# Node-phase matmul operands hT and wn widened to all 128 partitions, with setup zero-fill and reordered setup waits

A Trainium2 kernel in raw Bass, reviewed for correctness before it was run.

## The reference

~~~python
import numpy as np
import jax
import jax.numpy as jnp
def _softmax(x, axis=-1):
    return jax.nn.softmax(x, axis=axis)
def _gelu(x):
    return jax.nn.gelu(x, approximate=True)
def _silu(x):
    return jax.nn.silu(x)
def _sigmoid(x):
    return jax.nn.sigmoid(x)
def _layernorm(x, axis=-1, eps=1e-05):
    m = jnp.mean(x, axis=axis, keepdims=True)
    v = jnp.var(x, axis=axis, keepdims=True)
    return (x - m) / jnp.sqrt(v + eps)
def _scatter_add(tgt, idx, src, axis=0):
    return tgt.at[idx].add(src)
def _segment_sum(src, seg, n):
    return jax.ops.segment_sum(src, seg, n)
kernel_name = 'mk_gnn_preln_d2_gnn_r8_2914dc'
def setup_inputs(seed: int=0):
    np.random.seed(seed)
    _w = jnp.asarray
    def _rec_inputs():
        import jax
        import jax.numpy as jnp
        _gk = jax.random.key(seed)
        x = -0.0005121 + 1.001 * jax.random.normal(jax.random.fold_in(_gk, 1), (6250, 64), jnp.float32)
        _s = jax.random.randint(jax.random.fold_in(_gk, 2), (100000,), 0, 6250, jnp.int32)
        _d = jax.random.randint(jax.random.fold_in(_gk, 3), (100000,), 0, 6250, jnp.int32)
        _loop = jnp.arange(6250, dtype=jnp.int32)
        src = jnp.concatenate([_s, _d, _loop])
        dst = jnp.concatenate([_d, _s, _loop])
        _o = jnp.argsort(dst, stable=True)
        src = src[_o]
        dst = dst[_o]
        edge_attr_16 = 0.000254156 + 0.999948 * jax.random.normal(jax.random.fold_in(_gk, 11), (206250, 16), jnp.float32)
        edge_attr_32 = -5.3897e-05 + 0.999841 * jax.random.normal(jax.random.fold_in(_gk, 12), (206250, 32), jnp.float32)
        return (x, src, dst, edge_attr_16, edge_attr_32)
    x, src, dst, edge_attr_16, edge_attr_32 = _rec_inputs()
    def _L0_gnn_setup():
        import jax, jax.numpy as jnp
        import numpy as np
        N, E = (6250, 100000)
        IN_DIM, EDGE_DIM, OUT_DIM = (64, 16, 64)
        key = jax.random.key(seed)
        k1, k2, k3, k4, k5, k6, k7 = jax.random.split(key, 7)
        x = jax.random.normal(k1, (N, IN_DIM), dtype=jnp.float32)
        edge_index = jax.random.randint(k2, (2, E), 0, N, dtype=jnp.int64)
        edge_attr = jax.random.normal(k3, (E, EDGE_DIM), dtype=jnp.float32)
        s1 = 1.0 / np.sqrt(IN_DIM + EDGE_DIM)
        W1 = jax.random.uniform(k4, (IN_DIM + EDGE_DIM, OUT_DIM), jnp.float32, -s1, s1)
        b1 = jax.random.uniform(k5, (OUT_DIM,), jnp.float32, -s1, s1)
        s2 = 1.0 / np.sqrt(IN_DIM)
        Wres = jax.random.uniform(k6, (IN_DIM, OUT_DIM), jnp.float32, -s2, s2)
        bres = jax.random.uniform(k7, (OUT_DIM,), jnp.float32, -s2, s2)
        return {'x': x, 'edge_index': edge_index, 'edge_attr': edge_attr, 'W1': W1, 'b1': b1, 'Wres': Wres, 'bres': bres}
    _L0_gnn_all = _L0_gnn_setup()
    _L0_gnn_in = {k: v for k, v in _L0_gnn_all.items() if k in ('W1', 'b1', 'Wres', 'bres')}
    del _L0_gnn_all
    def _L1_gnn_setup():
        import jax, jax.numpy as jnp
        import numpy as np
        N = 6250
        E = 100000
        DIN = 64
        DE = 32
        HID = 32
        DOUT = 64
        def _lin_init(key, fan_in, fan_out):
            return jax.random.normal(key, (fan_in, fan_out), dtype=jnp.float32) / np.sqrt(fan_in)
        def _transformer_conv(x, src, dst, eattr, Wq, bq, Wk, bk, Wv, bv, We, Ws, bs, H, C, concat):
            n = x.shape[0]
            q = (x @ Wq + bq).reshape(n, H, C)
            k = (x @ Wk + bk).reshape(n, H, C)
            v = (x @ Wv + bv).reshape(n, H, C)
            e = (eattr @ We).reshape(-1, H, C)
            kj = k[src] + e
            alpha = jnp.sum(q[dst] * kj, axis=-1) / jnp.sqrt(jnp.float32(C))
            m = jax.ops.segment_max(alpha, dst, num_segments=n)
            a = jnp.exp(alpha - m[dst])
            s = jax.ops.segment_sum(a, dst, num_segments=n)
            a = a / (s[dst] + 1e-16)
            vj = v[src] + e
            out = jax.ops.segment_sum(a[..., None] * vj, dst, num_segments=n)
            out = out.reshape(n, H * C) if concat else jnp.mean(out, axis=1)
            return out + x @ Ws + bs
        key = jax.random.key(seed)
        ks = list(jax.random.split(key, 64))
        inp = {}
        inp['x'] = jax.random.normal(ks[0], (N, DIN), dtype=jnp.float32)
        inp['edge_attr'] = jax.random.normal(ks[1], (E, DE), dtype=jnp.float32)
        inp['edge_index'] = jax.random.randint(ks[2], (2, E), 0, N, dtype=jnp.int32)
        dims = [(DIN, 2, HID, 2 * HID), (2 * HID, 2, HID, 2 * HID), (2 * HID, 1, DOUT, DOUT)]
        ki = 3
        for l, (din, H, C, dskip) in enumerate(dims):
            HC = H * C
            inp[f'Wq{l}'] = _lin_init(ks[ki], din, HC)
            ki += 1
            inp[f'bq{l}'] = jnp.zeros((HC,), jnp.float32)
            inp[f'Wk{l}'] = _lin_init(ks[ki], din, HC)
            ki += 1
            inp[f'bk{l}'] = jnp.zeros((HC,), jnp.float32)
            inp[f'Wv{l}'] = _lin_init(ks[ki], din, HC)
            ki += 1
            inp[f'bv{l}'] = jnp.zeros((HC,), jnp.float32)
            inp[f'We{l}'] = _lin_init(ks[ki], DE, HC)
            ki += 1
            inp[f'Ws{l}'] = _lin_init(ks[ki], din, dskip)
            ki += 1
            inp[f'bs{l}'] = jnp.zeros((dskip,), jnp.float32)
        inp['prelu_a'] = jnp.asarray(0.25, dtype=jnp.float32)
        return inp
    _L1_gnn_all = _L1_gnn_setup()
    _L1_gnn_in = {k: v for k, v in _L1_gnn_all.items() if k in ('Wq0', 'bq0', 'Wk0', 'bk0', 'Wv0', 'bv0', 'We0', 'Ws0', 'bs0', 'Wq1', 'bq1', 'Wk1', 'bk1', 'Wv1', 'bv1', 'We1', 'Ws1', 'bs1', 'Wq2', 'bq2', 'Wk2', 'bk2', 'Wv2', 'bv2', 'We2', 'Ws2', 'bs2', 'prelu_a')}
    del _L1_gnn_all
    return {'x': x, 'src': src, 'dst': dst, 'edge_attr_16': edge_attr_16, 'edge_attr_32': edge_attr_32, 'L0_gnn_W1': _L0_gnn_in['W1'], 'L0_gnn_b1': _L0_gnn_in['b1'], 'L0_gnn_Wres': _L0_gnn_in['Wres'], 'L0_gnn_bres': _L0_gnn_in['bres'], 'L1_gnn_Wq0': _L1_gnn_in['Wq0'], 'L1_gnn_bq0': _L1_gnn_in['bq0'], 'L1_gnn_Wk0': _L1_gnn_in['Wk0'], 'L1_gnn_bk0': _L1_gnn_in['bk0'], 'L1_gnn_Wv0': _L1_gnn_in['Wv0'], 'L1_gnn_bv0': _L1_gnn_in['bv0'], 'L1_gnn_We0': _L1_gnn_in['We0'], 'L1_gnn_Ws0': _L1_gnn_in['Ws0'], 'L1_gnn_bs0': _L1_gnn_in['bs0'], 'L1_gnn_Wq1': _L1_gnn_in['Wq1'], 'L1_gnn_bq1': _L1_gnn_in['bq1'], 'L1_gnn_Wk1': _L1_gnn_in['Wk1'], 'L1_gnn_bk1': _L1_gnn_in['bk1'], 'L1_gnn_Wv1': _L1_gnn_in['Wv1'], 'L1_gnn_bv1': _L1_gnn_in['bv1'], 'L1_gnn_We1': _L1_gnn_in['We1'], 'L1_gnn_Ws1': _L1_gnn_in['Ws1'], 'L1_gnn_bs1': _L1_gnn_in['bs1'], 'L1_gnn_Wq2': _L1_gnn_in['Wq2'], 'L1_gnn_bq2': _L1_gnn_in['bq2'], 'L1_gnn_Wk2': _L1_gnn_in['Wk2'], 'L1_gnn_bk2': _L1_gnn_in['bk2'], 'L1_gnn_Wv2': _L1_gnn_in['Wv2'], 'L1_gnn_bv2': _L1_gnn_in['bv2'], 'L1_gnn_We2': _L1_gnn_in['We2'], 'L1_gnn_Ws2': _L1_gnn_in['Ws2'], 'L1_gnn_bs2': _L1_gnn_in['bs2'], 'L1_gnn_prelu_a': _L1_gnn_in['prelu_a']}
def reference(x, src, dst, edge_attr_16, edge_attr_32, L0_gnn_W1, L0_gnn_b1, L0_gnn_Wres, L0_gnn_bres, L1_gnn_Wq0, L1_gnn_bq0, L1_gnn_Wk0, L1_gnn_bk0, L1_gnn_Wv0, L1_gnn_bv0, L1_gnn_We0, L1_gnn_Ws0, L1_gnn_bs0, L1_gnn_Wq1, L1_gnn_bq1, L1_gnn_Wk1, L1_gnn_bk1, L1_gnn_Wv1, L1_gnn_bv1, L1_gnn_We1, L1_gnn_Ws1, L1_gnn_bs1, L1_gnn_Wq2, L1_gnn_bq2, L1_gnn_Wk2, L1_gnn_bk2, L1_gnn_Wv2, L1_gnn_bv2, L1_gnn_We2, L1_gnn_Ws2, L1_gnn_bs2, L1_gnn_prelu_a):
    import jax
    import jax.numpy as jnp
    def _L0_gnn_ref(x, edge_index, edge_attr, W1, b1, Wres, bres):
        import jax, jax.numpy as jnp
        import numpy as np
        N, E = (6250, 100000)
        IN_DIM, EDGE_DIM, OUT_DIM = (64, 16, 64)
        dst = edge_index[1]
        x_i = x[dst]
        msg_in = jnp.concatenate([x_i, edge_attr], axis=-1)
        msg = jax.nn.relu(msg_in @ W1 + b1)
        summed = jax.ops.segment_sum(msg, dst, num_segments=N)
        count = jax.ops.segment_sum(jnp.ones((msg.shape[0],), msg.dtype), dst, num_segments=N)
        aggr = summed / jnp.maximum(count, 1.0)[:, None]
        res = x @ Wres + bres
        return jax.nn.relu(aggr + res)
    def _L1_gnn_ref(x, edge_attr, edge_index, Wq0, bq0, Wk0, bk0, Wv0, bv0, We0, Ws0, bs0, Wq1, bq1, Wk1, bk1, Wv1, bv1, We1, Ws1, bs1, Wq2, bq2, Wk2, bk2, Wv2, bv2, We2, Ws2, bs2, prelu_a):
        import jax, jax.numpy as jnp
        import numpy as np
        N = 6250
        E = 100000
        DIN = 64
        DE = 32
        HID = 32
        DOUT = 64
        def _lin_init(key, fan_in, fan_out):
            return jax.random.normal(key, (fan_in, fan_out), dtype=jnp.float32) / np.sqrt(fan_in)
        def _transformer_conv(x, src, dst, eattr, Wq, bq, Wk, bk, Wv, bv, We, Ws, bs, H, C, concat):
            n = x.shape[0]
            q = (x @ Wq + bq).reshape(n, H, C)
            k = (x @ Wk + bk).reshape(n, H, C)
            v = (x @ Wv + bv).reshape(n, H, C)
            e = (eattr @ We).reshape(-1, H, C)
            kj = k[src] + e
            alpha = jnp.sum(q[dst] * kj, axis=-1) / jnp.sqrt(jnp.float32(C))
            m = jax.ops.segment_max(alpha, dst, num_segments=n)
            a = jnp.exp(alpha - m[dst])
            s = jax.ops.segment_sum(a, dst, num_segments=n)
            a = a / (s[dst] + 1e-16)
            vj = v[src] + e
            out = jax.ops.segment_sum(a[..., None] * vj, dst, num_segments=n)
            out = out.reshape(n, H * C) if concat else jnp.mean(out, axis=1)
            return out + x @ Ws + bs
        src, dst = (edge_index[0], edge_index[1])
        h = _transformer_conv(x, src, dst, edge_attr, Wq0, bq0, Wk0, bk0, Wv0, bv0, We0, Ws0, bs0, 2, HID, True)
        h = jnp.where(h >= 0, h, prelu_a * h)
        h = _transformer_conv(h, src, dst, edge_attr, Wq1, bq1, Wk1, bk1, Wv1, bv1, We1, Ws1, bs1, 2, HID, True)
        h = jnp.where(h >= 0, h, prelu_a * h)
        h = _transformer_conv(h, src, dst, edge_attr, Wq2, bq2, Wk2, bk2, Wv2, bv2, We2, Ws2, bs2, 1, DOUT, False)
        return h
    edge_index = jnp.stack([src, dst])
    h = jnp.maximum(_layernorm(x, axis=-1), 0.0)
    x = x + _L0_gnn_ref(h, edge_index, edge_attr_16, L0_gnn_W1, L0_gnn_b1, L0_gnn_Wres, L0_gnn_bres)
    h = jnp.maximum(_layernorm(x, axis=-1), 0.0)
    x = x + _L1_gnn_ref(h, edge_attr_32, edge_index, L1_gnn_Wq0, L1_gnn_bq0, L1_gnn_Wk0, L1_gnn_bk0, L1_gnn_Wv0, L1_gnn_bv0, L1_gnn_We0, L1_gnn_Ws0, L1_gnn_bs0, L1_gnn_Wq1, L1_gnn_bq1, L1_gnn_Wk1, L1_gnn_bk1, L1_gnn_Wv1, L1_gnn_bv1, L1_gnn_We1, L1_gnn_Ws1, L1_gnn_bs1, L1_gnn_Wq2, L1_gnn_bq2, L1_gnn_Wk2, L1_gnn_bk2, L1_gnn_Wv2, L1_gnn_bv2, L1_gnn_We2, L1_gnn_Ws2, L1_gnn_bs2, L1_gnn_prelu_a)
    return x
_drawn_inputs = setup_inputs
def setup_inputs(seed=0):
    import zlib
    import numpy as np
    out = dict(_drawn_inputs(seed))
    spreads = {'L1_gnn_bq0': (0.0, 0.517),
     'L1_gnn_bk0': (0.0, 0.8),
     'L1_gnn_bv0': (0.0, 0.1),
     'L1_gnn_bs0': (0.0, 0.1),
     'L1_gnn_bq1': (0.0, 0.3),
     'L1_gnn_bk1': (0.0, 0.8),
     'L1_gnn_bv1': (0.0, 0.1),
     'L1_gnn_bs1': (0.0, 0.1),
     'L1_gnn_bq2': (0.0, 0.339),
     'L1_gnn_bk2': (0.0, 0.8),
     'L1_gnn_bv2': (0.0, 0.1),
     'L1_gnn_bs2': (0.0, 0.1)}
    factors = {'edge_attr_16': 2.794}
    for name, (base, spread) in spreads.items():
        noise = np.random.default_rng([zlib.crc32(name.encode()), seed]).standard_normal(out[name].shape)
        drawn = base * np.exp(spread * noise) if base else spread * noise
        out[name] = jnp.asarray(drawn.astype(out[name].dtype))
    for name, factor in factors.items():
        out[name] = (out[name] * factor).astype(out[name].dtype)
    return out
~~~

## The kernel before

This version passed the check below.

Parts that the change does not touch are left out, as marked.

~~~python
import numpy as np
from contextlib import ExitStack
import concourse.bass as bass
from concourse import mybir
F32 = mybir.dt.float32
I32 = mybir.dt.int32
I16 = mybir.dt.int16
BF16 = mybir.dt.bfloat16
ALU = mybir.AluOpType
ACT = mybir.ActivationFunctionType
AX = mybir.AxisListType
BIG = 2.0 ** 99
EPS = 1e-5
T = 8
BE = 128 * T
BIAS = 6
W = 42
SL = 4
LAST = T - 1
class Sizes:
    def __init__(self, n, e):
        self.n = n
        self.e = e
        self.blocks = -(-e // BE)
        self.blocks += self.blocks % 2
        self.tiles = -(-(n + 1 + W) // 256) * 2
        self.nc = self.tiles * 128
        self.idle = n + 1
        self.quads = -(-self.tiles // 4)
        self.peel = (self.blocks - 4) % 3 + 1
        self.smax = W + self.blocks + -(-(n + 1) // W) + 3 + 3
        assert self.idle + W <= self.nc and self.smax <= 512
class At:
    def __init__(self, i, c):
        self.i, self.c = i, c
    def __add__(self, d):
        return At(self.i, self.c + d)
    def __sub__(self, d):
        return At(self.i, self.c - d)
    @property
    def slot(self):
        return self.c % 3
    def times(self, k, add):
        return self.i * k + (self.c // 3 * k + add)
    def value(self):
        return self.i * 3 + self.c
def gnn_program(nc, z, a):
    ctx = ExitStack()
    with ctx:
        build(nc, z, a, ctx)
def build(nc, z, a, ctx):
    B, NCOL, NT, SM = z.blocks, z.nc, z.tiles, z.smax
    N = z.n
    QUADS = z.quads
    order_q = list(range(QUADS - 2)) + [QUADS - 1, QUADS - 2]
    PIECE = [QUADS // 3, QUADS // 3, QUADS - 2 * (QUADS // 3)]
    FROM = [0, PIECE[0], PIECE[0] + PIECE[1]]
    KG = -(-SM // 4)
    def sb(name, shape, dt=F32):
        return ctx.enter_context(nc.sbuf_tensor(name, shape, dt))
    def pb(name, shape, dt=F32):
        return ctx.enter_context(nc.psum_tensor(name, shape, dt))
    def sem(name):
        return ctx.enter_context(nc.semaphore(name))
    XR = sb("XR", [128, NT, 64])
    WK = sb("WK", [128, NT, 64])
    KVS = sb("KVS", [128, NT, 128])
    hT = sb("hT", [65, NCOL])
    acc = sb("acc", [66, NCOL])
    SQ = sb("SQ", [128, NT, 64])
    st = sb("st", [128, 4, NT])
    bd16 = sb("bd16", [128, T * 64])
    wn = sb("wn", [65, 4, 256])
    bd32 = sb("bd32", [128, 3, 256])
    pra = sb("pra", [128, 1])
    dn = sb("dn", [128, 2, 4, 2])
    ident = sb("ident", [128, 128])
    cmat = sb("cmat", [128, W])
    cmb = sb("cmb", [128, W], BF16)
    idb = sb("idb", [128, 128], BF16)
    e0 = sb("e0", [64, 1])
    f0 = sb("f0", [128, 1])
    bf = sb("bf", [128, SM])
    pmi = sb("pmi", [128, 1], I32)
    pmf = sb("pmf", [128, 5])
    bfp = sb("bfp", [128, SM])
    tbl = sb("tbl", [128, SM, 2], I32)
    ntr = sb("ntr", [128, 1], I32)
    pcol = sb("pcol", [128, 2, 2])
    ones = sb("ones", [128, 128])
    stg = sb("stg", [128, SL, 4, 64])
    stq = sb("stq", [128, SL, 4, 192], BF16)
    rq = sb("rq", [128, 2, 4, 64])
    spare_cols = [0]
    def scratch(parts, a, b, dt=F32):
        c0 = spare_cols[0]
        spare_cols[0] += a * b
        v = KVS[0:parts, :, :].rearrange("p t c -> p (t c)")[:, c0:c0 + a * b]
        v = v if dt is F32 else v.bitcast(dt)
        return v.rearrange("p (a b) -> p a b", a=a)
    fl, flf = scratch(1, 2, B, I32), scratch(1, 2, B)
    wi, wf = scratch(1, 2, B, I32), scratch(1, 4, B)
    pe_, n3 = scratch(1, 4, B + 1), scratch(1, 2, SM)
    cmp_, dlh = scratch(128, 2, SM), scratch(128, 2, 128)
    ioi, iof = scratch(128, 1, SM, I32)[:, 0, :], scratch(128, 1, SM)[:, 0, :]
    Gall = sb("Gall", [128, 3 * T * 128])
    G = [Gall[:, 128 * T * u:128 * T * u + 128 * T].rearrange("p (j c) -> p j c", c=128) for u in range(3)]
    dwide = Gall[:, 0:B * T].bitcast(I32)
    dnarrow = Gall[:, B * T:B * T + B * T // 2].bitcast(I16)
    srcT = sb("srcT", [128, 4 * KG])
    kb = sb("kb", [128, 128], I16)
    oh = [sb(f"oh{u}", [128, PIECE[2], 128]) for u in range(3)]
    quarter = sb("quarter", [128, 1], I32)
    msk = sb("msk", [128, 4])
    prow = sb("prow", [128, 1])
    ioW = sb("ioW", [128, W])
    ioq = sb("ioq", [128, 4], I32)
    sdn = [sb(f"sdn{u}", [128, 3 * T], I32) for u in range(3)]
    ea = [sb(f"ea{u}", [128, 256]) for u in range(3)]
    dr = [sb(f"dr{u}", [16, 128], I32) for u in range(3)]
    qw = [sb(f"qw{u}", [128, 64], BF16) for u in range(3)]
    O = [sb(f"O{u}", [128, T, W]) for u in range(3)]
    Ob = [sb(f"Ob{u}", [128, T, W], BF16) for u in range(3)]
    db = [sb(f"db{u}", [128, T * 128], I16) for u in range(3)]
    OTs = [sb(f"OTs{u}", [128, T, 128], BF16) for u in range(3)]
    kj = sb("kj", [128, T, 64])
    vj = [sb(f"vj{u}", [128, T, 64]) for u in range(3)]
    vals = [sb(f"vals{u}", [128, T, 66]) for u in range(3)]
    al = [sb(f"al{u}", [128, 2 * T]) for u in range(3)]
    tb = [sb(f"tb{u}", [16, 128]) for u in range(3)]
    flg = [sb(f"flg{u}", [16, 128]) for u in range(3)]
    Fs = sb("Fs", [16, 128])
    fw = [sb(f"fw{u}", [128, T, 8], BF16) for u in range(3)]
    cont = [sb(f"cont{u}", [128, 1]) for u in range(3)]
    cr = sb("cr", [128, 8], BF16)
    fm = sb("fm", [128, T, 2])
    onb = sb("onb", [1, W], BF16)
    cb = sb("cb", [1, 2, 6 * (T + 1)], BF16)
    lm = [sb(f"lm{u}", [128, T]) for u in range(3)]
    X = sb("X", [W, 2, T + 1])
    Mm = sb("Mm", [W, 2])
    Mb = sb("Mb", [W, 8], BF16)
    d1 = sb("d1", [128, T, 2])
    df = sb("df", [W, 2])
    fb = [sb(f"fb{u}", [W, 66]) for u in range(3)]
    dd = sb("dd", [128, T, 2])
    pEall = pb("pE", [128, 3 * 512])
    pE = [pEall[:, 512 * u:512 * u + 512] for u in range(3)]
    pEhalf = [(256 * (2 * u - 1) % 1536 if u else 0, 256 * (2 * u) if u else 1280) for u in range(3)]
    pEspread = [pEall[:, :].rearrange("p (x r) -> p x r", r=256)[:, 0:6:5, :]] + [
        pEall[:, 256 * (2 * u - 1):256 * (2 * u + 1)].rearrange("p (x r) -> p x r", r=256) for u in (1, 2)]
    pEtiles = [v.rearrange("p x (h j c) -> p h x j c", h=2, c=64) for v in pEspread]
    pY = pb("pY", [128, 512])
    pQ = pb("pQ", [128, 512])
    pS = pb("pS", [128, 512])
    pG = pb("pG", [128, 512])
    pM = pb("pM", [128, 512])
    pAT = pS[0:16, 0:128]
    pFb = pS[:, 128:144]
    pMn = pY[0:W, 0:6 * (T + 1)]
    pMe = pM[:, 0:6 * T]
    pIo = pM[:, 6 * T:6 * T + W]
    pQd = pM[:, 6 * T + W:6 * T + W + QUADS]
    pPick = pG[:, :].rearrange("p (i c) -> p i c", i=4)
    pSumY = pY[:, 256:256 + W]
    pFac = pG[0:66, 64:65]
    pFacS = pS[0:66, 200:201]
    pFacY = pY[0:66, 200:201]
    def dram(name, shape, dt=F32):
        return nc.dram_tensor(name, shape, dt, kind="Internal").ap()
    PT = dram("PT", [NCOL, 192], BF16)
    D16 = dram("D16", [B, BE], I16)
    K16 = dram("K16", [4 * KG, 128], I16)
    KV = [dram(f"KV{l}", [NCOL, 128]) for l in range(3)]
    QT = [dram(f"QT{l}", [NCOL, 192], BF16) for l in range(3)]
    def place(names):
        return {n: k + 1 for k, n in enumerate(names)}
    def row(v, m):
        return v.rearrange("(a m) -> a m", a=1) if m else v
    s_w = sem("weights_landed")
    s_x = sem("x_landed")
    s_fl = sem("firsts_landed")
    s_dw = sem("dst_landed")
    s_dn = sem("narrow_dst_stored")
    s_o = sem("out_landed")
    s_kn = sem("keys_stored")
    key_P, key_V = sem("keys_P"), sem("keys_V")
    su_V, su_P, su_G, su_A = sem("setup_V"), sem("setup_P"), sem("setup_G"), sem("setup_A")
    NWL = 4 + T + 3 * (6 + 4 + 2) + 1
    W_ALL = 16 * NWL
    HB = B // 2
    pSV = place(["bd16", "bd32", "cmb", "idb", "iof", "flf", "span", "spanf", "guess", "guessf", "rest",
                 "under", "over1", "zero", "one", "windows", "fix", "windows1", "scan", "delta", "step", "step0", "pcol", "f0", "cmp0", "dlh0", "cmp1", "dlh1",
                 "base", "base1", "over", "base2", "tbase", "tblock", "n0", "n1", "n2", "ntr", "me0", "onb",
                 "cb", "cbh0", "cbh1", "rowf", "rowf4", "row1", "row2", "row12", "rowin", "thirds", "below", "third", "rowbase", "narrow", "iop", "quads", "quads1", "quads2", "prow", "srcT", "ioW", "ioq"] + [f"qz{u}" for u in range(3)]
                + [f"flg{u}" for u in range(3)] + [f"one{u}" for u in range(3)])
    pSP = place(["t0", "d0", "t1", "d1", "f0", "s0", "s1", "g0", "g1"])
    pSG = place(["ident0", "cmat0", "e00", "ones", "ident", "cmat", "e0", "row", "iota"])
    idle = float(z.idle)
    def sync_setup(e):
        e.dma_start(dwide, a["dr"].rearrange("b j p -> (b j p)").rearrange("(p c) -> p c", p=128)).then_inc(s_dw, 16)
        e.dma_start(XR[:, :, :], a["x"].rearrange("(t p) c -> p t c", p=128)).then_inc(s_x, 16)
        e.wait_ge(su_V, pSV["bd32"])
        e.dma_start(wn[0:64, 0, 128:192], a["W1"][0:64, :]).then_inc(s_w, 16)
        e.dma_start(wn[64:65, 0, 128:192], row(a["b1"], 1)).then_inc(s_w, 16)
        e.dma_start(wn[0:64, 0, 192:256], a["Wres"]).then_inc(s_w, 16)
        e.dma_start(wn[64:65, 0, 192:256], row(a["bres"], 1)).then_inc(s_w, 16)
        for j in range(T):
            e.dma_start(bd16[16 * j:16 * j + 16, 64 * j:64 * j + 64], a["W1"][64:80, :]).then_inc(s_w, 16)
        for l in range(3):
            for m, c in enumerate("kvqs"):
                e.dma_start(wn[0:64, l + 1, 64 * m:64 * m + 64], a[f"W{c}{l}"]).then_inc(s_w, 16)
                e.dma_start(wn[64:65, l + 1, 64 * m:64 * m + 64], row(a[f"b{c}{l}"], 1)).then_inc(s_w, 16)
            for j in range(4):
                e.dma_start(bd32[32 * j:32 * j + 32, l, 64 * j:64 * j + 64], a[f"We{l}"]).then_inc(s_w, 16)
        e.wait_ge(su_V, pSV["narrow"])
        e.dma_start(D16.rearrange("b m -> (b m)").rearrange("(p c) -> p c", p=128), dnarrow).then_inc(s_dn, 16)
        e.dma_start(pra[:, :], a["prelu"].rearrange("(a m) -> a m", a=1).to_broadcast([128, 1])).then_inc(s_w, 16)
    def scalar_setup(e):
        e.dma_start(fl[:, 0, :], a["dst_first"]).then_inc(s_fl, 16)
        e.dma_start(fl[:, 1, :], a["dst_last"]).then_inc(s_fl, 16)
        e.wait_ge(su_G, pSG["ones"])
        e.activation(hT[64:65, :], ones[64:65, 0:1].to_broadcast([1, NCOL]), ACT.Copy).then_inc(su_A, 1)
        e.activation(acc[:, :], ones[0:66, 0:1].to_broadcast([66, NCOL]), ACT.Copy, scale=0.0).then_inc(su_A, 1)
    def pool_setup(e):
        e.memset(ident[:, :], 0.0).then_inc(su_G, 1)
        e.memset(cmat[:, :], 0.0).then_inc(su_G, 1)
        e.memset(e0[:, :], 0.0).then_inc(su_G, 1)
        e.memset(ones[:, :], 1.0).then_inc(su_G, 1)
        e.wait_ge(su_G, pSG["ones"])
        e.affine_select(out=ident[:, :], in_=ident[:, :], compare_op=ALU.not_equal, fill=1.0,
                        base=0, pattern=[[-1, 128]], channel_multiplier=1).then_inc(su_G, 1)
        e.affine_select(out=cmat[:, :], in_=cmat[:, :], compare_op=ALU.not_equal, fill=1.0,
                        base=-127, pattern=[[128, W]], channel_multiplier=1).then_inc(su_G, 1)
        e.affine_select(out=e0[:, :], in_=e0[:, :], compare_op=ALU.not_equal, fill=1.0,
                        base=0, pattern=[[1, 1]], channel_multiplier=1).then_inc(su_G, 1)
        e.iota(pmi[:, :], pattern=[[0, 1]], base=0, channel_multiplier=1).then_inc(su_G, 1)
        e.iota(ioi[:, :], pattern=[[1, SM]], base=0, channel_multiplier=0).then_inc(su_G, 1)
    def vector_setup(e):
        e.memset(bd16[:, :], 0.0).then_inc(su_V, 1)
        e.memset(bd32[:, :, :], 0.0).then_inc(su_V, 1)
        e.wait_ge(su_G, pSG["iota"])
        e.tensor_copy(cmb[:, :], cmat[:, :]).then_inc(su_V, 1)
        e.tensor_copy(idb[:, :], ident[:, :]).then_inc(su_V, 1)
        e.tensor_copy(iof[:, :], ioi[:, :]).then_inc(su_V, 1)
        e.wait_ge(s_fl, 32)
        e.tensor_copy(flf[:, :, :], fl[:, :, :]).then_inc(su_V, 1)
        e.tensor_tensor(wi[:, 0, :], fl[:, 1, :], fl[:, 0, :], ALU.subtract).then_inc(su_V, 1)
        e.wait_ge(su_V, pSV["span"])
        e.tensor_copy(wf[:, 0, :], wi[:, 0, :]).then_inc(su_V, 1)
        e.wait_ge(su_V, pSV["spanf"])
        e.tensor_scalar(wi[:, 1, :], wf[:, 0, :], 1.0 / W, None, ALU.mult).then_inc(su_V, 1)
        e.wait_ge(su_V, pSV["guess"])
        e.tensor_copy(wf[:, 1, :], wi[:, 1, :]).then_inc(su_V, 1)
        e.wait_ge(su_V, pSV["guessf"])
        e.scalar_tensor_tensor(wf[:, 0, :], wf[:, 1, :], -float(W), wf[:, 0, :], ALU.mult, ALU.add).then_inc(su_V, 1)
        e.wait_ge(su_V, pSV["rest"])
        e.tensor_scalar(wf[:, 2, :], wf[:, 0, :], 0.0, None, ALU.is_lt).then_inc(su_V, 1)
        e.tensor_scalar(wf[:, 3, :], wf[:, 0, :], float(W), None, ALU.is_ge).then_inc(su_V, 1)
        e.wait_ge(su_V, pSV["over1"])
        e.memset(pe_[:, :, :], 0.0).then_inc(su_V, 1)
        e.wait_ge(su_V, pSV["zero"])
        e.memset(pe_[:, 3, :], 1.0).then_inc(su_V, 1)
        e.wait_ge(su_V, pSV["one"])
        e.tensor_tensor(pe_[:, 0, 0:B], wf[:, 1, :], wf[:, 3, :], ALU.add).then_inc(su_V, 1)
        e.wait_ge(su_V, pSV["windows"])
        e.tensor_tensor(pe_[:, 0, 0:B], pe_[:, 0, 0:B], wf[:, 2, :], ALU.subtract).then_inc(su_V, 1)
        e.wait_ge(su_V, pSV["fix"])
        e.tensor_scalar(pe_[:, 0, 0:B], pe_[:, 0, 0:B], 1.0, None, ALU.add).then_inc(su_V, 1)
        e.wait_ge(su_V, pSV["windows1"])
        e.tensor_tensor_scan(pe_[:, 1, 1:B + 1], pe_[:, 3, 0:B], pe_[:, 0, 0:B], 0.0,
                             ALU.mult, ALU.add).then_inc(su_V, 1)
        e.wait_ge(su_V, pSV["scan"])
        e.scalar_tensor_tensor(pe_[:, 2, 0:B], pe_[:, 1, 0:B], -float(W), flf[:, 0, :],
                               ALU.mult, ALU.add).then_inc(su_V, 1)
        e.wait_ge(su_V, pSV["delta"])
        e.tensor_tensor(pe_[:, 0, 0:B - 1], pe_[:, 2, 1:B], pe_[:, 2, 0:B - 1], ALU.subtract).then_inc(su_V, 1)
        e.wait_ge(su_V, pSV["step"])
        e.memset(pe_[:, 0, B - 1:B], 0.0).then_inc(su_V, 1)
        e.wait_ge(su_P, pSP["f0"])
        e.tensor_copy(pcol[0:HB, :, :], pQ[0:HB, 0:4].rearrange("p (a b) -> p a b", a=2)).then_inc(su_V, 1)
        e.tensor_copy(f0[:, :], pQ[:, 4:5]).then_inc(su_V, 1)
        e.wait_ge(su_V, pSV["pcol"])
        for k in range(2):
            e.tensor_scalar(cmp_[0:HB, k, :], iof[0:HB, :], pcol[0:HB, 0, k:k + 1], None,
                            ALU.is_ge).then_inc(su_V, 1)
            e.tensor_scalar(dlh[0:HB, k, :], ones[0:HB, :], pcol[0:HB, 1, k:k + 1], None,
                            ALU.mult).then_inc(su_V, 1)
        e.wait_ge(su_P, pSP["g1"])
        e.wait_ge(su_V, pSV["f0"])
        e.scalar_tensor_tensor(bf[:, :], iof[:, :], float(W), pG[:, 0:SM], ALU.mult, ALU.add).then_inc(su_V, 1)
        e.wait_ge(su_V, pSV["base"])
        e.tensor_scalar(bf[:, :], bf[:, :], f0[:, 0:1], idle, ALU.add, ALU.min).then_inc(su_V, 1)
        e.tensor_scalar(cmp_[:, 0, :], pS[:, 0:SM], float(B), idle, ALU.is_ge, ALU.mult).then_inc(su_V, 1)
        e.wait_ge(su_V, pSV["over"])
        e.tensor_tensor(bf[:, :], bf[:, :], cmp_[:, 0, :], ALU.max).then_inc(su_V, 1)
        e.wait_ge(su_V, pSV["base2"])
        e.tensor_copy(tbl[:, :, 1], bf[:, :]).then_inc(su_V, 1)
        e.tensor_scalar(tbl[:, :, 0], pS[:, 0:SM], float(B - 1), None, ALU.min).then_inc(su_V, 1)
        e.tensor_scalar(n3[:, 0, :], iof[0:1, :], 3.0, 4.0 + z.peel, ALU.mult, ALU.add).then_inc(su_V, 1)
        e.wait_ge(su_V, pSV["n0"])
        e.tensor_scalar(n3[:, 0, :], n3[:, 0, :], pe_[:, 1, B:B + 1], None, ALU.is_le).then_inc(su_V, 1)
        e.wait_ge(su_V, pSV["n1"])
        e.tensor_reduce(n3[:, 1, 0:1], n3[:, 0, :], AX.X, ALU.add).then_inc(su_V, 1)
        e.wait_ge(su_V, pSV["n2"])
        e.tensor_copy(ntr[0:1, :], n3[:, 1, 0:1]).then_inc(su_V, 1)
        e.memset(pMe, 0.0).then_inc(su_V, 1)
        e.memset(onb[:, :], 1.0).then_inc(su_V, 1)
        e.memset(cb[:, :, :], 0.0).then_inc(su_V, 1)
        e.wait_ge(su_V, pSV["cb"])
        for h in range(2):
            e.memset(cb[:, h, 0:(T + 1) * (3 * h + 3)].rearrange(
                "p (j m) -> p j m", m=3 * h + 3)[:, :, 2 * h + 2:3 * h + 3], -BIG).then_inc(su_V, 1)
        e.tensor_copy(pmf[:, 0:1], pmi[:, :]).then_inc(su_V, 1)
        e.tensor_copy(pmf[:, 4:5], pmi[:, :]).then_inc(su_V, 1)
        e.wait_ge(su_V, pSV["rowf"])
        e.tensor_scalar(pmf[:, 1:2], pmf[:, 0:1], float(W), -float(W), ALU.is_ge, ALU.mult).then_inc(su_V, 1)
        e.tensor_scalar(pmf[:, 2:3], pmf[:, 0:1], 2.0 * W, -float(W), ALU.is_ge, ALU.mult).then_inc(su_V, 1)
        e.wait_ge(su_V, pSV["row2"])
        e.tensor_tensor(pmf[:, 3:4], pmf[:, 1:2], pmf[:, 2:3], ALU.add).then_inc(su_V, 1)
        e.wait_ge(su_V, pSV["row12"])
        e.tensor_tensor(pmf[:, 0:1], pmf[:, 0:1], pmf[:, 3:4], ALU.add).then_inc(su_V, 1)
        e.tensor_scalar(cmp_[:, 1, 0:W + 1], iof[:, 0:W + 1], 3.0, None, ALU.mult).then_inc(su_V, 1)
        e.wait_ge(su_V, pSV["thirds"])
        e.tensor_scalar(cmp_[:, 1, 0:W + 1], cmp_[:, 1, 0:W + 1], pmf[:, 4:5], None, ALU.is_le).then_inc(su_V, 1)
        e.wait_ge(su_V, pSV["below"])
        e.tensor_reduce(pmf[:, 4:5], cmp_[:, 1, 0:W + 1], AX.X, ALU.add).then_inc(su_V, 1)
        e.wait_ge(su_V, pSV["third"])
        e.tensor_scalar(bfp[:, :], bf[:, :], pmf[:, 4:5], -1.0, ALU.add, ALU.add).then_inc(su_V, 1)
        e.wait_ge(s_dw, 16)
        e.tensor_copy(dnarrow, dwide).then_inc(su_V, 1)
        e.tensor_copy(pIo, iof[:, 0:W]).then_inc(su_V, 1)
        for k, q in enumerate(order_q):
            if k == q and k:
                continue
# ... lines 336 to 346 left out
    def tensor_setup(e):
        e.wait_ge(su_V, pSV["step0"])
        e.wait_ge(su_G, pSG["iota"])
        for k in range(2):
            e.matmul(pQ[0:HB, k:k + 1], pe_[:, 1, 1 + k:B + 1:2], ones[0:1, 0:1],
                     start=True, stop=True).then_inc(su_P, 1)
            e.matmul(pQ[0:HB, 2 + k:3 + k], pe_[:, 0, k:B:2], ones[0:1, 0:1],
                     start=True, stop=True).then_inc(su_P, 1)
        e.matmul(pQ[:, 4:5], ones[0:1, :], flf[:, 0, 0:1], start=True, stop=True).then_inc(su_P, 1)
        e.wait_ge(su_V, pSV["dlh1"])
        for k in range(2):
            e.matmul(pS[:, 0:SM], ones[0:HB, :], cmp_[0:HB, k, :],
                     start=k == 0, stop=k == 1).then_inc(su_P, 1)
        for k in range(2):
# ... lines 361 to 370 left out
    def tensor_keys(e, ready):
        for sm, v in ready:
            e.wait_ge(sm, v)
        for g in range(4):
            p = e.transpose(pQ[0:KG, 128 * g:128 * g + 128], srcT[:, KG * g:KG * g + KG], ident[:, :])
        p.then_inc(key_P, 1)
    def vector_keys(e):
# ... lines 378 to 384 left out
    NG = -(-NT // 4)
    tiles_of = [min(4, NT - 4 * c) for c in range(NG)]
    PART = 4
# ... lines 388 to 391 left out
    def node_phase(name, kind, w, H, kv, qt):
# ... lines 393 to 396 left out
        rows = 64 + H
        func = ACT.Relu if norm else ACT.Copy
        kv_landed, qt_landed = list(kv_stored), list(qt_stored)
        before_qt = {}
# ... lines 401 to 448 left out
        for c in late:
            oP += [(o, c) for o in q_P]
            oA += [(o, c) for o in q_A]
            oV += [(o, c) for o in q_V]
        pV, pP, pA, pG_ = place(oV), place(oP), place(oA), place(oG)
        def round_of(c):
            return next(n for n, r in enumerate(rounds) if c in r[0])
# ... lines 456 to 476 left out
        def fold_P(e, c):
# ... lines 478 to 480 left out
            for j in range(tiles_of[c]):
                p = e.transpose(ra[:, rows * j:rows * j + rows], acc[0:rows, cover(c, j)], ident[0:rows, 0:rows])
            p.then_inc(own["P"], 1)
        def columns_P(e, c):
# ... lines 485 to 490 left out
            if norm:
                for j in range(tiles_of[c]):
                    p = e.transpose(col_bank[c % 2][0:64, 128 * j:128 * j + 128], WK[:, 4 * c + j, :], ident[:, :])
            else:
                for h in range(tiles_of[c] // 2):
                    two = WK[:, 4 * c + 2 * h:4 * c + 2 * h + 2, :].rearrange("p t c -> p (t c)")
                    p = e.transpose(col_bank[c % 2][:, 128 * h:128 * h + 128], two, ident[:, :])
            p.then_inc(own["P"], 1)
        def rows_P(e, c):
# ... lines 500 to 502 left out
            for j in range(tiles_of[c]):
                p = e.matmul(kv_bank[c % 2][:, 128 * j:128 * j + 128], hT[:, cover(c, j)], wn[:, w, 0:128],
                             start=True, stop=True)
            p.then_inc(own["P"], 1)
        def query_P(e, c):
# ... lines 508 to 510 left out
            for j in range(tiles_of[c]):
                p = e.matmul(q_bank[c % 2][:, 128 * j:128 * j + 128], hT[:, cover(c, j)], wn[:, w, 128:256],
                             start=True, stop=True)
            p.then_inc(own["P"], 1)
# ... lines 515 to 535 left out
        def columns_A(e, c):
            e.wait_ge(own["P"], pP["tr", c])
            if norm:
                e.activation(hT[0:64, 512 * c:512 * c + 128 * tiles_of[c]],
                             col_bank[c % 2][0:64, 0:128 * tiles_of[c]], func).then_inc(own["A"], 1)
                return
            h2 = tiles_of[c] // 2
            cols = hT[0:64, 512 * c:512 * c + 256 * h2].rearrange("p (h k n) -> p h k n", h=h2, k=2)
            halves = [col_bank[c % 2][64 * k:64 * k + 64, 0:128 * h2].rearrange("p (h n) -> p h n", h=h2)
                      for k in range(2)]
            e.activation(cols[:, :, 0, :], halves[0], func)
            e.activation(cols[:, :, 1, :], halves[1], func).then_inc(own["A"], 1)
        def rows_A(e, c):
            m = tiles_of[c]
            e.wait_ge(own["P"], pP["mm", c])
            e.activation(KVS[:, cells(c), :], kv_bank[c % 2][:, 0:128 * m].rearrange("p (t c) -> p t c", t=m),
                         ACT.Copy).then_inc(own["A"], 1)
        def query_A(e, c):
            g, m = c % SL, tiles_of[c]
# ... lines 555 to 557 left out
            e.wait_ge(own["P"], pP["qs", c])
            e.activation(stg[:, g, 0:m, :], both[:, :, 0:64], ACT.Copy).then_inc(own["A"], 1)
            e.activation(SQ[:, cells(c), :], both[:, :, 64:128], ACT.Copy).then_inc(own["A"], 1)
            if before_qt[c]:
                e.wait_ge(s_qt[g], before_qt[c])
            e.wait_ge(own["A"], pA["qf", c])
            e.activation(stq[:, g, 0:m, 0:64], stg[:, g, 0:m, :], ACT.Copy).then_inc(own["A"], 1)
        def sync(e):
            if kv is not None:
# ... lines 567 to 592 left out
        def fold_V_ops(e, c):
# ... lines 594 to 603 left out
            e.tensor_tensor(
                val.rearrange("p t (h c) -> p t h c", h=H), pr[:, :, 0:64].rearrange("p t (h c) -> p t h c", h=H),
                den.unsqueeze(3).to_broadcast([128, m, H, 64 // H]), ALU.mult).then_inc(own["V"], 1)
            e.wait_ge(own["V"], pV["avg", c])
            e.tensor_tensor(val, val, skip, ALU.add).then_inc(own["V"], 1)
# ... lines 609 to 617 left out
        def norm_V_ops(e, n, fo):
            ts = slice(4 * fo[0], min(4 * fo[-1] + 4, NT))
            wide = [st[:, k, ts].unsqueeze(2).to_broadcast([128, ts.stop - ts.start, 64]) for k in range(4)]
            if folds:
                e.wait_ge(own["V"], pV[end_V, fo[-1]])
# ... lines 623 to 653 left out
    def edge_pass(name, kind, l, heads, qtab, kvtab, eat):
        H, C = heads, 64 // heads
        scale = 1.0 / float(np.sqrt(np.float32(C)))
        att = kind == "att"
        AR = 64 + H
# ... lines 659 to 672 left out
        FULL = "ZABCD" if att else "ZABC"
        DRAIN = ("ABCD", "BCD", "CD", "D") if att else ("ABC", "BC", "C")
# ... lines 675 to 683 left out
        K = {k: len(order[k]) for k in order}
        NL = 6 if att else 1
# ... lines 686 to 716 left out
        def v_O(e, s):
# ... lines 718 to 720 left out
            return e.scalar_tensor_tensor(
                O[u][:, :, :], sdn[u][:, T:2 * T].unsqueeze(2).to_broadcast([128, T, W]),
                bf[:, bass.ds(s.value(), 1)],
                columns.unsqueeze(1).to_broadcast([128, T, W]), ALU.subtract, ALU.is_equal)
        def v_OT(e, s):
            u = s.slot
# ... lines 727 to 744 left out
        def v_sel(e, s, inc, n):
# ... lines 746 to 749 left out
            e.wait_ge(sel_V, sel_at(s, 0))
            e.tensor_tensor(msk[:, :], ioq[:, :], quarter[:, :].to_broadcast([128, 4]),
                            ALU.is_equal).then_inc(sel_V, 1)
            e.wait_ge(sel_V, sel_at(s, 1))
# ... lines 754 to 761 left out
        def v_oh(e, s):
# ... lines 763 to 766 left out
            return e.scalar_tensor_tensor(
                oh[s.slot][:, 0:m, :], kb[:, :].unsqueeze(1).to_broadcast([128, m, 128]), prow[:, 0:1],
                pQd[:, f:f + m].unsqueeze(2).to_broadcast([128, m, 128]), ALU.subtract, ALU.is_equal)
        def v_kj(e, s):
            u = s.slot
# ... lines 772 to 801 left out
        def masked(e, s, out):
            return e.tensor_tensor(out, pFb[:, 0:H * T].rearrange("p (h j) -> p j h", h=H),
                                   lm[s.slot][:, :].unsqueeze(2).to_broadcast([128, T, H]), ALU.mult)
        def v_fhi(e, s):
            after(e, "P", "Fb", s)
# ... lines 807 to 840 left out
        def v_vals(e, s):
            u = s.slot
            after(e, "A", "wide", s)
            return e.tensor_tensor(
                vals[u][:, :, 0:64].rearrange("p j (h c) -> p j h c", h=H),
                vj[u][:, :, :].rearrange("p j (h c) -> p j h c", h=H),
                weights(s).unsqueeze(3).to_broadcast([128, T, H, C]), ALU.mult)
        clipped = "the setup clips every entry of the table to this range"
        def base_at(e, s):
# ... lines 850 to 869 left out
        def v_half(e, s, h2):
            u, js = s.slot, slice(h2 * T // 2, (h2 + 1) * T // 2)
            return e.tensor_tensor(
                vals[u][:, js, 0:64].rearrange("p j (h c) -> p j h c", h=H),
                vj[u][:, js, :].rearrange("p j (h c) -> p j h c", h=H),
                vals[u][:, js, 64:64 + H].unsqueeze(3).to_broadcast([128, T // 2, H, C]), ALU.mult)
        def v_acc(e, s):
            if att:
# ... lines 878 to 921 left out
        def p_aT(e, s):
            u = s.slot
            after(e, "V", "alpha", s)
            hold(e)
            return e.transpose(pAT[0:H * T, :], al[u][:, 0:H * T], ident[:, :])
        def p_Fb(e, s):
            after(e, "V", "scan", s)
            hold(e)
            return e.transpose(pFb[:, 0:H * T], Fs[0:H * T, :], ident[0:H * T, 0:H * T])
        def p_Mc(e, s):
            return e.matmul(pMn[:, 0:(T + 1) * 3 * H], onb[0:1, :], cb[0:1, H - 1, 0:(T + 1) * 3 * H],
# ... lines 933 to 970 left out
        def p_fac(e, s, fac=pFac):
            return e.matmul(fac[0:AR, :], fb[s.slot][:, 0:AR], e0[0:W, :], start=True, stop=True)
        def a_tb(e, s):
            u = s.slot
            ge16(e, s_l, NL, s)
            return e.activation(tb[u][0:H * T, :], dr[u][0:H * T, :], ACT.Identity, scale=BIG)
        def a_lb(e, s):
            u = s.slot
            after(e, "V", "O", s)
            return e.activation(fw[u][:, :, 2 * H:3 * H], lm[u][:, :].unsqueeze(2).to_broadcast([128, T, H]),
                                ACT.Copy, scale=BIG)
        def a_Ob(e, s):
            u = s.slot
            return e.activation(Ob[u][:, :, :], O[u][:, :, :], ACT.Copy)
        def a_fb(e, s):
            after(e, "V", "df", s)
            return e.activation(
                fb[s.slot][:, 0:64].rearrange("p (h c) -> p h c", h=H),
                df[:, 0:H].unsqueeze(2).to_broadcast([W, H, C]), ACT.Exp, scale=scale)
        def a_fbw(e, s):
            return e.activation(fb[s.slot][:, 64:64 + H], df[:, 0:H], ACT.Exp, scale=scale)
# ... lines 992 to 1000 left out
        dV, dP, dA = (sem(f"{name}_drain_{k}") for k in "VPA") if att else (None, None, None)
        nV = place(["sel0", "fhi1", "fm1", "flo1", "cr1", "d1_2", "d_2", "flag0", "vals2", "facc3", "acc3",
                    "X1", "Mhi1", "Mm1", "Mlo1", "df1", "O0", "d1_1", "d_1", "kj0", "prod0", "alpha0", "vals1",
                    "scan0", "facc2", "acc2", "fhi0", "fm0", "flo0", "cr0", "vj0",
                    "X0", "Mhi0", "Mm0", "Mlo0", "df0", "d1_0", "d_0", "half0", "vals0",
                    "facc1", "acc1", "facc0", "acc0"])
        nP = place(["Fb1", "q0", "agg3", "Mn1", "Me1", "agg2", "aT0", "Fb0", "Mn0", "Me0", "agg1", "fac0", "agg0"])
        nA = place(["tb0", "lb0", "w2", "fb1", "fbw1", "Ob0", "w1", "fb0", "fbw0", "w0"])
        def vector_drain(e, n):
            s0 = At(n, 2 + z.peel)
# ... lines 1011 to 1096 left out
        def one_hot(e, s):
            u = s.slot
            return e.scalar_tensor_tensor(
                O[u][:, :, :], sdn[u][:, T:2 * T].unsqueeze(2).to_broadcast([128, T, W]),
                bf[:, bass.ds(s.value(), 1)],
                ioW[:, :].unsqueeze(1).to_broadcast([128, T, W]), ALU.subtract, ALU.is_equal)
        def weigh(e, s):
            u = s.slot
            return e.tensor_tensor(
                vals[u][:, :, 0:64].rearrange("p j (h c) -> p j h c", h=H),
                vj[u][:, :, :].rearrange("p j (h c) -> p j h c", h=H),
                vals[u][:, :, 64:64 + H].unsqueeze(3).to_broadcast([128, T, H, C]), ALU.mult)
        def maxima(e, s, k):
            e.tensor_reduce(X[:, 0:H, :], pmn.rearrange("p j (k h) -> p h j k", h=H), AX.X, ALU.add).then_inc(dV, 1)
# ... lines 1111 to 1118 left out
        def tensor_drain(e, n):
# ... lines 1120 to 1122 left out
            hold(e)
            e.transpose(pFb[:, 0:H * T], Fs[0:H * T, :], ident[0:H * T, 0:H * T]).then_inc(dP, 1)
            for j in range(T - 1):
                p_q(e, s0, j)
# ... lines 1127 to 1149 left out
            hold(e)
            e.transpose(pAT[0:H * T, :], al[s0.slot][:, 0:H * T], ident[:, :]).then_inc(dP, 1)
            e.wait_ge(dV, nV["scan0"])
            hold(e)
            e.transpose(pFb[:, 0:H * T], Fs[0:H * T, :], ident[0:H * T, 0:H * T]).then_inc(dP, 1)
            p_Mc(e, s0)
            e.wait_ge(dV, nV["acc2"])
# ... lines 1157 to 1196 left out
        def scalar_drain(e, n):
# ... lines 1198 to 1200 left out
            after(e, "V", "scan", s1)
            e.activation(fw[s0.slot][:, :, 2 * H:3 * H], lm[s0.slot][:, :].unsqueeze(2).to_broadcast([128, T, H]),
                         ACT.Copy, scale=BIG).then_inc(dA, 1)
            e.wait_ge(dV, nV["d_2"])
            a_w(e, s2).then_inc(dA, 1)
# ... lines 1206 to 1219 left out
        def factor(e, s):
            return e.activation(
                fb[s.slot][:, 0:64].rearrange("p (h c) -> p h c", h=H),
                df[:, 0:H].unsqueeze(2).to_broadcast([W, H, C]), ACT.Exp, scale=scale)
        def missing(e, k, t, first, last):
            t4 = t + BIAS
# ... lines 1226 to 1511 left out
        def load_db(e, s, b):
            u = s.slot
            if not att and not fresh(s):
                after(e, "V", "OT", s - 3)
                hold(e)
            e.dma_start(db[u][:, :], D16[bass.ds(b, 1), :].to_broadcast([128, T * 128])).then_inc((s_l if att else s_d)[u], 16)
        def load_keys(e, s):
            if not (isinstance(s.i, int) and s.c == first_pick):
                after(e, "V", "oh", s - 4)
                hold(e)
            e.dma_start(kb[:, :], K16[bass.ds(s.value(), 1), :].to_broadcast([128, 128])).then_inc(s_k, 16)
        def load_rows(e, s, b, base):
            u = s.slot
# ... lines 1525 to 1564 left out
        def sync(e, ready):
# ... lines 1566 to 1578 left out
            if att:
                after(e, "V", "oh", At(n, 1 + z.peel))
                hold(e)
                e.dma_start(kb[:, :], K16[0:1, :].to_broadcast([128, 128])).then_inc(s_k, 16)
        def pool_step(e, s):
            b = block_of(e, s)
# ... lines 1585 to 1595 left out
        AHEAD = 2
# ... lines 1597 to 1625 left out
    for l in range(3):
        H = 2 if l < 2 else 1
# ... lines 1628 to 1679 left out
    def _(e):
        vector_setup(e)
        e.wait_ge(su_V, len(pSV))
        first["V"](e, [(s_x, 16)])
        mean_pass["V"](e, [(su_A, 2), first["done"]["V"]])
        e.tensor_scalar(bfp[:, :], bf[:, :], pmf[:, 0:1], None, ALU.add).then_inc(bfp_V, 1)
        e.memset(df[:, :], 0.0).then_inc(fold_V, 1)
# ... lines 1687 to 1694 left out
    def _(e):
        tensor_setup(e)
        first["P"](e, [(su_A, 1), (s_w, W_ALL)])
        mean_pass["P"](e, [(s_w, W_ALL), first["done"]["V"], first["done"]["A"], (su_V, len(pSV))])
        mean_end["P"](e, [(fold_V, 1)])
# ... lines 1700 to 1740 left out
def kernel(**inputs):
# ... lines 1742 to 1746 left out
    a = {k: nc.dram_tensor(f"in_{k}", v.shape, mybir.dt.from_np(v.dtype), kind="ExternalInput").ap()
         for k, v in arrays.items()}
    a["out"] = nc.dram_tensor("out_0", (z.n, 64), F32, kind="ExternalOutput").ap()
# ... lines 1750 to 1753 left out
~~~

## The change

The projections of the node phases contract 64 features plus one bias row. The change makes the contraction span the full array height of 128 by giving `hT` and `wn` 128 partitions each. Rows 65 to 127 are filled with zeros on both sides, so the products stay the same. The ones row and the zero rows of `hT` come from one ScalarE copy of column 64 of the identity matrix, and GpSimd clears the lower half of `wn` before the weight DMAs land.

~~~diff
--- before.py
+++ after.py
@@ -64,14 +64,14 @@
         return ctx.enter_context(nc.semaphore(name))
     XR = sb("XR", [128, NT, 64])
     WK = sb("WK", [128, NT, 64])
     KVS = sb("KVS", [128, NT, 128])
-    hT = sb("hT", [65, NCOL])
+    hT = sb("hT", [128, NCOL])
     acc = sb("acc", [66, NCOL])
     SQ = sb("SQ", [128, NT, 64])
     st = sb("st", [128, 4, NT])
     bd16 = sb("bd16", [128, T * 64])
-    wn = sb("wn", [65, 4, 256])
+    wn = sb("wn", [128, 4, 256])
     bd32 = sb("bd32", [128, 3, 256])
     pra = sb("pra", [128, 1])
     dn = sb("dn", [128, 2, 4, 2])
     ident = sb("ident", [128, 128])
@@ -194,14 +194,15 @@
                  "base", "base1", "over", "base2", "tbase", "tblock", "n0", "n1", "n2", "ntr", "me0", "onb",
                  "cb", "cbh0", "cbh1", "rowf", "rowf4", "row1", "row2", "row12", "rowin", "thirds", "below", "third", "rowbase", "narrow", "iop", "quads", "quads1", "quads2", "prow", "srcT", "ioW", "ioq"] + [f"qz{u}" for u in range(3)]
                 + [f"flg{u}" for u in range(3)] + [f"one{u}" for u in range(3)])
     pSP = place(["t0", "d0", "t1", "d1", "f0", "s0", "s1", "g0", "g1"])
-    pSG = place(["ident0", "cmat0", "e00", "ones", "ident", "cmat", "e0", "row", "iota"])
+    pSG = place(["ident0", "cmat0", "e00", "ones", "wn0", "ident", "cmat", "e0", "row", "iota"])
     idle = float(z.idle)
     def sync_setup(e):
         e.dma_start(dwide, a["dr"].rearrange("b j p -> (b j p)").rearrange("(p c) -> p c", p=128)).then_inc(s_dw, 16)
         e.dma_start(XR[:, :, :], a["x"].rearrange("(t p) c -> p t c", p=128)).then_inc(s_x, 16)
         e.wait_ge(su_V, pSV["bd32"])
+        e.wait_ge(su_G, pSG["wn0"])
         e.dma_start(wn[0:64, 0, 128:192], a["W1"][0:64, :]).then_inc(s_w, 16)
         e.dma_start(wn[64:65, 0, 128:192], row(a["b1"], 1)).then_inc(s_w, 16)
         e.dma_start(wn[0:64, 0, 192:256], a["Wres"]).then_inc(s_w, 16)
         e.dma_start(wn[64:65, 0, 192:256], row(a["bres"], 1)).then_inc(s_w, 16)
@@ -218,16 +219,17 @@
         e.dma_start(pra[:, :], a["prelu"].rearrange("(a m) -> a m", a=1).to_broadcast([128, 1])).then_inc(s_w, 16)
     def scalar_setup(e):
         e.dma_start(fl[:, 0, :], a["dst_first"]).then_inc(s_fl, 16)
         e.dma_start(fl[:, 1, :], a["dst_last"]).then_inc(s_fl, 16)
-        e.wait_ge(su_G, pSG["ones"])
-        e.activation(hT[64:65, :], ones[64:65, 0:1].to_broadcast([1, NCOL]), ACT.Copy).then_inc(su_A, 1)
+        e.wait_ge(su_G, pSG["ident"])
+        e.activation(hT[64:128, :], ident[64:128, 64:65].to_broadcast([64, NCOL]), ACT.Copy).then_inc(su_A, 1)
         e.activation(acc[:, :], ones[0:66, 0:1].to_broadcast([66, NCOL]), ACT.Copy, scale=0.0).then_inc(su_A, 1)
     def pool_setup(e):
         e.memset(ident[:, :], 0.0).then_inc(su_G, 1)
         e.memset(cmat[:, :], 0.0).then_inc(su_G, 1)
         e.memset(e0[:, :], 0.0).then_inc(su_G, 1)
         e.memset(ones[:, :], 1.0).then_inc(su_G, 1)
+        e.memset(wn[64:128, :, :], 0.0).then_inc(su_G, 1)
         e.wait_ge(su_G, pSG["ones"])
         e.affine_select(out=ident[:, :], in_=ident[:, :], compare_op=ALU.not_equal, fill=1.0,
                         base=0, pattern=[[-1, 128]], channel_multiplier=1).then_inc(su_G, 1)
         e.affine_select(out=cmat[:, :], in_=cmat[:, :], compare_op=ALU.not_equal, fill=1.0,
~~~

## The check

The check is the build for the chip, then a run in the instruction-level simulator with its race detector on. The run must end, and the outputs must be finite and agree with the reference within bounds. The ways it can end:

A. it passes
B. a data race: two accesses to the same memory (SBUF, PSUM or DRAM) that nothing orders, a PSUM bank conflict among them
C. a semaphore race: a wait that different increments can meet, or an increment or clear that is not ordered with a wait and can change what the wait sees
D. deadlock or hang: instructions wait on each other for ever, whether the build finds the cycle, the simulator stops, or the run times out
E. NaN or inf turns up in an output or on the way
F. wrong values: finite, but they differ from the reference by more than the check allows
G. a read of memory that was never written or still holds another tile's data, or an access out of bounds
H. the build refuses the kernel: no space, an operand or instruction that the hardware rules do not allow, or a check of the builder such as low-precision accumulation
I. the chip stops the program with an error

## The review, before the run

**Values in the new rows.** `ident` is cleared, then `affine_select` with `pattern=[[-1, 128]]`, `channel_multiplier=1` and `fill=1.0` puts 1 where partition equals column. Column 64 over partitions 64 to 127 is therefore 1 followed by 63 zeros. The copy from `ident[64:128, 64:65].to_broadcast([64, NCOL])` gives `hT` row 64 equal to 1 and rows 65 to 127 equal to 0, over all 6400 columns. `wn[64:128, :, :]` is zero except row 64, which the bias DMAs overwrite. The added products are 0 times 0, so no NaN arises and the sums are unchanged.

**Uninitialised reads.** `rows_P` and `query_P` read `hT[:, cover(c, j)]` and `wn[:, w, ...]`, now 128 deep. Rows 0 to 63 of `hT` are still written by `columns_A`. Rows 64 to 127 are written by a single instruction over the whole width. `wn[0:64, 0, 0:128]` has no writer among the weight DMAs, as before. The change does not alter which columns are read.

**Order of memset against bias DMA on wn.** This place deserves the least trust, because two writers now touch row 64. The memset is the fifth GpSimd increment and `pSG` lists `wn0` fifth. `sync_setup` has `e.wait_ge(su_G, pSG["wn0"])` before the first `wn` DMA. Every visible DMA to `wn` is in that function after that line, so a late zero cannot erase a bias.

**Reads of wn by TensorE.** `tensor_setup` waits for `su_G` to reach `iota`, now 10, which covers the memset. `first["P"]` then waits for `(s_w, W_ALL)`. The number of DMAs is unchanged: 4 + T + 3·12 + 1, which matches `NWL`.

**Reads of hT rows 64 to 127.** ScalarE waits for `pSG["ident"]`, now 6, and `affine_select` on `ident` is the sixth increment. The wait also covers `ones` at 4, which the following `acc` fill reads. TensorE waits for `(su_A, 1)` before the first phase. That increment comes from the copy that writes all 64 rows. Nothing shown rewrites them later.

**Semaphore counts.** The ten GpSimd instructions are ident0, cmat0, e00, ones, wn0, ident, cmat, e0, row and iota, in exactly the order of the list. The GpSimd wait for `ones` (4) sits after the `wn0` memset. It can be met at 4 or 5, but all increments come from one in-order queue, so 4 still proves that the first four are complete. The same idiom exists in `vector_setup`, where `pcol` is awaited after `f0` has been issued. Waits are by name, so they shift with the list.

**Deadlock.** The memsets wait on nothing. The only wait in `pool_setup` is on earlier increments of the same engine. Sync and ScalarE wait only on GpSimd and VectorE work that does not depend on them at that point. The VectorE `bd32` increment also comes before any of its waits.

**Space.** A tensor with 65 partitions already reserves its bytes on every partition. The free sizes of `hT` (25,600 bytes) and `wn` (4,096 bytes) do not change, so the SBUF budget is the same.

**Operand rules.** The memset and the activation both start at partition 64 and cover 64 partitions, within range. Input and output of the copy share start partition 64. The matmul operands both start at partition 0 with K=128, and M=128 and N=128 as before. The PSUM output, its bank and the start flags are untouched.

**Hidden uses.** Omitted code could pair `hT` or `wn` with a 65-row operand. The visible reads slice both as `[:, ...]` together and the visible writes name rows explicitly, so a mismatch is unlikely.

Chances: A 94%, B 1.5%, C 1%, D 0.5%, E 0.5%, F 0.5%, G 1%, H 1%, I 0%.

Forecast: A

## The result

The version failed with a data race.

~~~text
RaceCondition: Serialization hazard (Pool instruction with Q7 core 4 writing SBUF partitions 64-79 then Pool instruction with Q7 core 0 writing SBUF partitions 64-79): the earlier instruction is Pool instruction #8 and engine Pool is only synchronized with Pool instructions through #4 when the current instruction issues; two Q7 cores both reading, or both writing, the same 16 SBUF partitions at the same time can corrupt data and hang the Pool engine (seen on trn2 hardware). Make the Pool engine wait for the earlier instruction's completion before it issues the current one.
Earlier instruction:
I-1559 :  PL Memset out=[dt.float32@ones_set:[[128, 128], [1, 128]]] mode=Const constant=1065353216  update:S[setup_G]++1
Current instruction:
I-1560 :  PL Memset out=[dt.float32@wn_set+65536:[[1024, 64], [1, 1024]]] mode=Const constant=0  update:S[setup_G]++1
~~~

## The repair

A later version passed the same check. Against the failing version:

~~~diff
--- before.py
+++ after.py
@@ -222,19 +222,19 @@
         e.dma_start(fl[:, 1, :], a["dst_last"]).then_inc(s_fl, 16)
         e.wait_ge(su_G, pSG["ident"])
         e.activation(hT[64:128, :], ident[64:128, 64:65].to_broadcast([64, NCOL]), ACT.Copy).then_inc(su_A, 1)
         e.activation(acc[:, :], ones[0:66, 0:1].to_broadcast([66, NCOL]), ACT.Copy, scale=0.0).then_inc(su_A, 1)
     def pool_setup(e):
         e.memset(ident[:, :], 0.0).then_inc(su_G, 1)
         e.memset(cmat[:, :], 0.0).then_inc(su_G, 1)
         e.memset(e0[:, :], 0.0).then_inc(su_G, 1)
         e.memset(ones[:, :], 1.0).then_inc(su_G, 1)
-        e.memset(wn[64:128, :, :], 0.0).then_inc(su_G, 1)
+        e.memset(wn[:, :, :], 0.0).then_inc(su_G, 1)
         e.wait_ge(su_G, pSG["ones"])
         e.affine_select(out=ident[:, :], in_=ident[:, :], compare_op=ALU.not_equal, fill=1.0,
                         base=0, pattern=[[-1, 128]], channel_multiplier=1).then_inc(su_G, 1)
         e.affine_select(out=cmat[:, :], in_=cmat[:, :], compare_op=ALU.not_equal, fill=1.0,
                         base=-127, pattern=[[128, W]], channel_multiplier=1).then_inc(su_G, 1)
         e.affine_select(out=e0[:, :], in_=e0[:, :], compare_op=ALU.not_equal, fill=1.0,
                         base=0, pattern=[[1, 1]], channel_multiplier=1).then_inc(su_G, 1)
         e.iota(pmi[:, :], pattern=[[0, 1]], base=0, channel_multiplier=1).then_inc(su_G, 1)
         e.iota(ioi[:, :], pattern=[[1, SM]], base=0, channel_multiplier=0).then_inc(su_G, 1)
~~~

## Why

The fault is the new line `e.memset(wn[64:128, :, :], 0.0).then_inc(su_G, 1)`, placed directly after `e.memset(ones[:, :], 1.0).then_inc(su_G, 1)` with no wait between them. Both run on GpSimd, which is eight Q7 cores that share each instruction.

The message shows how the work is split. For the `ones` memset, which starts at partition 0, partitions 64-79 belong to core 4. For the `wn` memset, which starts at partition 64, the same partitions belong to core 0. The tool therefore counts cores from an instruction's start partition, 16 partitions to a core. By the same count partitions 80-127 move from cores 5, 6 and 7 to cores 1, 2 and 3; the message names only the first group.

The order of events follows. Core 0 finishes its share of `ones`, partitions 0-15, and takes the next instruction. It then writes `wn` at partitions 64-79 while core 4 may still be writing `ones` there. The two tensors lie at different addresses; the rule in the message concerns two cores writing the same 16 partitions, not the same bytes.

The message adds that Pool is "only synchronized with Pool instructions through #4", while the `ones` memset is #8. None of the four memsets before the `wn` line in `pool_setup` is waited on before it. The only visible wait, `e.wait_ge(su_G, pSG["ones"])`, comes after the `wn` memset.

By the code there is a second pair of the same kind. That wait asks for 4 and `wn0` is the fifth increment, so the `affine_select` on all of `ident` could put core 4 on partitions 64-79 while core 0 is still clearing `wn` there. The printed message stops at the first pair, so no run shows this one.

The repair changes one line, to `e.memset(wn[:, :, :], 0.0)`. The memset now starts at partition 0, so core 4 has partitions 64-79 in it as in `ones`, and in the `affine_select` on `ident` that follows. Each group of 16 partitions stays with one core throughout `pool_setup`, where the `e0` instructions also start at partition 0. By the tool's count the conflict is gone, and the check passed without a new wait.

The wider memset also clears rows 0-63, which are DMA targets. The line `e.wait_ge(su_G, pSG["wn0"])` already stands before every visible DMA into `wn`, so no new race follows. Clearing those rows is a side effect; the weights overwrite most of them, and the zeros in rows 64-127 were there before the repair.

The lines that played no part are the taller `hT` and `wn`, the new `wn0` entry in `pSG`, the wait in `sync_setup`, the wait in `scalar_setup` and the ScalarE copy from `ident`. All of them stand unchanged in the version that passed.

Another repair would keep the narrow memset, wait for `ones` before it and wait for `wn0` before the first `affine_select`; not run. Moving the existing wait up alone should leave the second pair open; also not run.

The evidence does not settle whether the failing version would have computed right values, since the check stopped before any comparison.

## On a chip

It can do harm: the tool's message says that two Q7 cores writing the same 16 partitions at the same time "can corrupt data and hang the Pool engine (seen on trn2 hardware)". The Trainium skill's page "GPSIMD Engine Reference" supports the cause, that a core may start the next Pool instruction while others are still in the previous one, but it describes stale reads and not this write pair. Whether these two memsets would overlap badly on a given run is not shown.

## The review in hindsight

The review forecast A and gave B 1.5%. It looked at the order of the Pool instructions for two purposes: the increments, where "all increments come from one in-order queue, so 4 still proves that the first four are complete" is not contradicted, and deadlock, where it wrote "The memsets wait on nothing". It set the new memset against the bias DMAs and TensorE, but did not ask whether the memset could overlap in time, on different Q7 cores, with the Pool instruction just before it.

The step "The memset and the activation both start at partition 64 and cover 64 partitions, within range" checked bounds only. It was right about the bounds, but it did not ask whether the start partition changes which core does the work.

The Trainium skill's page "GPSIMD Engine Reference" states that consecutive Pool instructions are no barrier between cores. In the code, the `wn` memset is the only instruction in `pool_setup` that starts at a partition other than 0, and no wait separates it from four earlier memsets. Together these facts could have raised a suspicion before any run, although that page does not state the message's rule about two cores writing the same 16 partitions. That page's table of cores, read as absolute partitions, would have hidden the shift; the tool's message shows that the split counts from the instruction's start.

The analysis of the values, the semaphore counts and the wait before the `wn` DMAs was not contradicted by either run.

## What to carry to other kernels

When a change adds a GpSimd instruction, check it against every earlier and later Pool instruction that no wait separates from it, even if they touch different tensors. Note each one's start partition: one that starts at 64 puts core 0 where a full-height one puts core 4, and without a wait the two cores can write the same 16 partitions at once. In this kernel, starting the memset at the same partition as its neighbours passed the check; waiting for completion on both sides of the odd one is another repair to consider, not run here. Neither replaces checking the data dependencies between cores.
